# A change to a kernel

A Trainium2 kernel in raw Bass. Each change is traced through the code before it is run; then its result is given, and at the end why.

## The inputs

From the reference program:

~~~python
kernel_name = 'mk_adaln_attn_ffn_d1_seqx_r8_ce6c6a'
~~~

The reference program's inputs, by name, type and shape:

~~~text
x: float32 [32, 32, 512]
itok_B_0_15: int32 [32]
itok_B_78_3631: int32 [32]
L0_cond_weights: float32 [16, 32, 32]
L0_attn_Wq: float32 [512, 4096]
L0_attn_bq: float32 [4096]
L0_attn_Wk: float32 [512, 4096]
L0_attn_bk: float32 [4096]
L0_attn_Wv: float32 [512, 4096]
L0_attn_bv: float32 [4096]
L0_attn_Wo: float32 [4096, 512]
L0_attn_bo: float32 [512]
L0_attn_gq: float32 [4096]
L0_attn_gk: float32 [4096]
L0_cond2_log_dt: float32 [32]
L0_cond2_C: float32 [32, 64, 2]
L0_cond2_log_A_real: float32 [32, 64]
L0_cond2_A_imag: float32 [32, 64]
L0_cond2_D: float32 [32]
L0_ffn_gate: float32 [8, 16]
L0_ffn_kernel: float32 [512, 512]
L0_ffn_bias: float32 [512]
L0_ffn_lora_A: float32 [16, 32, 512]
L0_ffn_lora_B: float32 [16, 512, 32]
L0_ffn_lora_A_shared: float32 [32, 512]
L0_ffn_lora_B_shared: float32 [512, 32]
~~~

## The kernel

This version passes the check below. Parts that the changes do not touch are left out, as marked.

~~~python
from contextlib import ExitStack
import concourse.bass as bass
from concourse import mybir
F32 = mybir.dt.float32
F32R = mybir.dt.float32r
I32 = mybir.dt.int32
ALU = mybir.AluOpType
ACT = mybir.ActivationFunctionType
AX_X = mybir.AxisListType.X
P = 128
BATCH, SEQ, FEAT = 32, 32, 512
TOK = BATCH * SEQ
HEADS, HD = 32, 128
INNER = HEADS * HD
KC = FEAT // P
G = TOK // P
BPG = P // SEQ
HALF = TOK // 2
QUAD = 4
NQ = HEADS // QUAD
NCOND, NLORA, RANK = 16, 16, 32
NSTATE = 64
CL, CA = 32, FEAT // 32
PADL = P + FEAT
RMS_EPS = 1e-6
PI = 3.141592653589793
C1 = 6.28125
C2 = 0.0019350051879882812
# ... lines 29 to 34 stand in the diff
    ctx = ExitStack()
    with ctx:
        def sb(name, shape, dt=F32, scope=ctx):
            return scope.enter_context(nc.sbuf_tensor(name, shape, dt))
        def sem(name):
            return ctx.enter_context(nc.semaphore(name))
        def overlay(*lots):
            made = []
            for n, lot in enumerate(lots):
# ... lines 44 to 49 left out
        def bank(n, width=512):
            return psum[:, n * 512:n * 512 + width]
# ... lines 52 to 55 left out
        params = sb("params", [P, 9, 32])
        bo_t = sb("bo_t", [P, KC])
        gqk = sb("gqk", [P, HEADS])
# ... lines 59 to 68 left out
        PARAM = dict(bq=0, bk=1, gq=2, gk=3, bv=4, log_a=5, a_im=6, c_re=7, c_im=8)
        def param(name):
            return params[:, PARAM[name], :]
        (toep1,), (mix_hi, mix_lo) = overlay(
            [("toep1", [P, 16, 512], F32)],
            [("mix_hi", [P, KC, TOK], F32R), ("mix_lo", [P, KC, TOK], F32R)])
        (select, mix_w, cond_nat, cond_i, cond_f, onehot, prm_nat, bo_nat, bo_rev, delta, len_i, len_f, gate_b), (toep0,), (scores,) = overlay(
            [("select", [P, 4, BATCH, 32], F32), ("mix_w", [P, G, P], F32), ("cond_nat", [P, 4, 32], F32),
             ("cond_i", [P, BATCH], I32), ("cond_f", [P, BATCH], F32), ("onehot", [P, 4, BATCH], F32),
             ("prm_nat", [32, 10, P], F32), ("bo_nat", [KC, P], F32), ("bo_rev", [KC, P], F32), ("delta", [P, BPG, 32], F32),
             ("len_i", [P, BATCH], I32), ("len_f", [P, BATCH], F32), ("gate_b", [P, G, NLORA], F32)],
            [("toep0", [P, 16, 512], F32)],
            [("scores", [P, HEADS, G, 32], F32)])
        (ang, expo, mult, quarter), (acc,) = overlay(
            [("ang", [P, 67, 32], F32), ("expo", [P, 48, 32], F32), ("mult", [P, 67], F32),
             ("quarter", [P, 67], F32)],
            [("acc", [P, KC, TOK], F32)])
        (turns, prod), (k_sb, kzero), (gate_sel,), (sm_s, sm_e) = overlay(
            [("turns", [P, 32, 32], F32), ("prod", [P, 32, 32], F32)],
            [("k_sb", [CA, 32, CL], F32), ("kzero", [32, P], F32)],
            [("gate_sel", [P, 4, G, RANK], F32)],
            [("sm_s", [P, QUAD, G, 32], F32), ("sm_e", [P, QUAD, G, 32], F32)])
        (lb_nat,), (wv_raw,) = overlay([("lb_nat", [P, KC, NLORA * RANK], F32)], [("wv_raw", [P, KC, 512], F32)])
# ... lines 92 to 102 stand in the diff
             ("b_eff", [P, 2, FEAT], F32), ("b_t", [P, 4, FEAT], F32), ("ax", [2 * RANK + 1, 2, P], F32),
             ("o_stage", [P, 2, FEAT], F32), ("flip", [P, P], F32), ("las_nat", [RANK, FEAT], F32), ("lbs_nat", [P, KC, RANK], F32)],
            [("v_sb", [P, G, 512], F32), ("p_blocks", [P, QUAD, G, P], F32),
             ("attn_hi", [P, QUAD, TOK], F32R), ("attn_lo", [P, QUAD, TOK], F32R),
             ("wo_hi", [P, QUAD, FEAT], F32R), ("wo_lo", [P, QUAD, FEAT], F32R)])
        small = sb("small", [P, 16, 32])
        SM = {n: i for i, n in enumerate("log_dt dt ea xr th den rden thx ex t0 t1 er ei nr ni t2".split())}
        SM["cr2"], SM["ci2"] = SM["xr"], SM["th"]
        def sm(name, lo=0, hi=P):
            return small[lo:hi, SM[name], :]
        x_in = [sem("x_in0"), sem("x_in1")]
        cond_in, prm_in, c_in, misc_in = sem("cond_in"), sem("prm_in"), sem("c_in"), sem("misc_in")
        c_dup = sem("c_dup")
        const_ok, sel_const, delta_ok = sem("const_ok"), sem("sel_const"), sem("delta_ok")
        condf_ok, hot_ok, sel_ok = sem("condf_ok"), sem("hot_ok"), sem("sel_ok")
        zero_ok = sem("zero_ok")
        prm_mm, prm_ok = sem("prm_mm"), sem("prm_ok")
        mixw_mm, mixw_ok = sem("mixw_mm"), sem("mixw_ok")
        mix_mm, mixhi_ok, mixlo_ok = sem("mix_mm"), sem("mixhi_ok"), sem("mixlo_ok")
        gqk_ok = sem("gqk_ok")
        w_in = [sem("w_in0"), sem("w_in1")]
# ... lines 124 to 130 stand in the diff
        wv_in, wo_in = sem("wv_in"), sem("wo_in")
        wvhi_ok, wvlo_ok, wohi_ok, wolo_ok = sem("wvhi_ok"), sem("wvlo_ok"), sem("wohi_ok"), sem("wolo_ok")
        v_mm, v_ok, pv_mm, ahi_ok, alo_ok = (sem(n) for n in ("v_mm", "v_ok", "pv_mm", "ahi_ok", "alo_ok"))
        wo_mm, acc_ok = sem("wo_mm"), sem("acc_ok")
        blocks_zero, soft, e_ok, p_ok = sem("blocks_zero"), sem("soft"), sem("e_ok"), sem("p_ok")
        toep_in0, toep_in1, lb_in, la_in, ffn_in, sh_in = (sem(n) for n in ("toep_in0", "toep_in1", "lb_in", "la_in", "ffn_in", "sh_in"))
        bias_in, flip_ok, xrev_ok = sem("bias_in"), sem("flip_ok"), sem("xrev_ok")
        gatep_ok, gsel_ok, mask_ok = sem("gatep_ok"), sem("gsel_ok"), sem("mask_ok")
        x2p_ok, bt_mm, bt_ok, sh_mm, sh_ok = (sem(n) for n in ("x2p_ok", "bt_mm", "bt_ok", "sh_mm", "sh_ok"))
        ae_mm, ae_ok, be_mm, be_ok, be_in = (sem(n) for n in ("ae_mm", "ae_ok", "be_mm", "be_ok", "be_in"))
        conv_mm, y_ok, ax_one, ax_mm, ax_ok = (sem(n) for n in ("conv_mm", "y_ok", "ax_one", "ax_mm", "ax_ok"))
        out_mm, out_ok = sem("out_mm"), sem("out_ok")
        out_dma = [sem("out_dma0"), sem("out_dma1")]
# ... lines 144 to 148 left out
        def every_partition(ap, n, parts=P):
            return bass.AP(ap.tensor, 0, [[0, parts], [1, n]])
        def repeat(ap, axis, n):
            dims = [list(d) for d in ap.ap]
            dims.insert(axis, [0, n])
            return bass.AP(ap.tensor, ap.offset, dims)
        def backwards(ap):
            dims = [list(d) for d in ap.ap]
            n = dims[-1][1]
            dims[-1] = [-1, n]
            return bass.AP(ap.tensor, ap.offset + n - 1, dims)
        def chunks_backwards(tile):
# ... lines 161 to 166 stand in the diff
            sp.dma_start(x_nat[:, 0:4, :], x_rows[:, 0:4, :]).then_inc(x_in[0], 16)
            def load_qk(h, slot):
                for m in range(2):
                    sp.dma_start(w_raw[:, slot, m], wqk_cols[m][:, :, bass.ds(h * HD, HD)]).then_inc(w_in[slot], 16)
            load_qk(0, 0)
            sp.dma_start(x_nat[:, 4:8, :], x_rows[:, 4:8, :]).then_inc(x_in[1], 16)
            load_qk(1, 1)
            with sp.Fori(1, HEADS // 2) as i:
# ... lines 175 to 177 left out
            def load_v(t):
                sp.dma_start(wv_raw[:], wv_cols[:, :, bass.ds(t * 512, 512)]).then_inc(wv_in, 16)
            def load_o(t):
                sp.dma_start(wo_raw[:], wo_rows[:, bass.ds(t * QUAD, QUAD), :]).then_inc(wo_in, 16)
# ... lines 182 to 193 left out
            sp.dma_start(toep0[:], bass.AP(kpad.tensor, 1, [[1, P], [PADL, 16], [1, 512]])).then_inc(toep_in0, 16)
# ... lines 195 to 200 left out
            sp.dma_start(toep1[:], bass.AP(kpad.tensor, 16 * PADL + 1, [[1, P], [PADL, 16], [1, 512]])).then_inc(toep_in1, 16)
# ... lines 202 to 205 left out
            for g in range(G):
                sp.dma_start(lora_b_t[2 * RANK:2 * RANK + 1, g, :], every_partition(ffn_b, FEAT, 1)).then_inc(bias_in, 16)
            sp.wait_ge(be_ok, 2)
            for g in range(G):
                sp.dma_start(lora_b_t[RANK:2 * RANK, g, :], b_eff[quadrant(g % 4), g // 4, :]).then_inc(be_in, 16)
# ... lines 211 to 216 left out
        def _(pool):
            gp = nc.gpsimd
            for j in range(4):
                gp.iota(rowgrp[quadrant(j), :], [[4, 4]], base=j, channel_multiplier=0,
# ... lines 221 to 227 left out
            gp.tensor_tensor(delta[:, 0:2, :], delta[:, 0:2, :], delta[:, 2:4, :], ALU.add).then_inc(delta_ok, 1)
            pool.wait_ge(delta_ok, 3)
            gp.tensor_tensor(delta32[:], delta[:, 0, :], delta[:, 1, :], ALU.add).then_inc(delta_ok, 1)
# ... lines 231 to 235 left out
            for part in range(2):
                src = prm_nat[:, 9, :].rearrange("h (n two) -> h n two", two=2)[:, :, part]
                gp.tensor_copy(prm_nat[:, 7 + part, :].rearrange("h (d n) -> h d n", d=2),
                               repeat(src, 1, 2)).then_inc(c_dup, 1)
# ... lines 240 to 242 left out
            gp.memset(sumsq[:], 0.0).then_inc(zero_ok, 1)
            pool.wait_ge(misc_in, 64)
            count = [0]
            def step(ins):
                count[0] += 1
                ins.then_inc(ssm, 1)
                pool.wait_ge(ssm, count[0])
# ... lines 250 to 253 left out
            last.then_inc(mask_ok, 1)
            for j in range(4):
                gp.tensor_copy(gate_p[quadrant(j), :, :],
                               gate_b[quadrant(j), :, j::4].rearrange("p b k -> p k b")).then_inc(gatep_ok, 1)
                pool.wait_ge(gatep_ok, j + 1)
            pool.wait_ge(prm_ok, 1)
            gp.tensor_tensor(gqk[:], param("gq"), param("gk"), ALU.mult).then_inc(gqk_ok, 1)
            pool.wait_ge(mix_mm, G)
            for g in range(G):
                row = x_nat[:, g, :].rearrange("p (c n) -> p c n", n=P)
                tmp = turns[:, 0:16, :].rearrange("p a b -> p (a b)")
                step(gp.tensor_copy(tmp, x_nat[:, g, :]))
                step(gp.tensor_copy(row, backwards(tmp.rearrange("p (c n) -> p c n", n=P))))
            gp.memset(sm("t2"), 0.0).then_inc(xrev_ok, 1)
            gp.iota(mult[:, 0:32], [[1, 32]], base=0, channel_multiplier=0, allow_small_or_imprecise_dtypes=True)
            gp.iota(mult[:, 32:64], [[0, 2], [32, 16]], base=0, channel_multiplier=0, allow_small_or_imprecise_dtypes=True)
            gp.memset(mult[:, 64:66], 1.0)
            step(gp.memset(mult[:, 66:67], 0.5))
            step(gp.memset(quarter[:], 0.0))
# ... lines 273 to 286 stand in the diff
                k, pr, an = turns[:, 0:b - a, :], prod[:, 0:b - a, :], ang[:, a:b, :]
                qt = repeat(quarter[:, a:b], 2, 32)
                step(gp.tensor_scalar(k, an, 1.0 / (2 * PI), None, ALU.mult))
                step(gp.tensor_tensor(k, k, qt, ALU.add))
                step(gp.tensor_scalar(k, k, MAGIC, None, ALU.add))
                step(gp.tensor_scalar(k, k, -MAGIC, None, ALU.add))
                for part in (C1, C2, C3):
                    step(gp.tensor_scalar(pr, k, -part, None, ALU.mult))
                    step(gp.tensor_tensor(an, an, pr, ALU.add))
# ... lines 296 to 303 stand in the diff
            step(gp.tensor_tensor(sm("er"), sm("t0"), cos_th, ALU.mult))
            step(gp.tensor_tensor(sm("t1"), sin_half, sin_half, ALU.mult))
            step(gp.tensor_scalar(sm("t1"), sm("t1"), -2.0, None, ALU.mult))
            step(gp.tensor_tensor(sm("er"), sm("er"), sm("t1"), ALU.add))
            step(gp.tensor_tensor(sm("ei"), sm("ex"), sin_th, ALU.mult))
            step(gp.tensor_tensor(sm("t0"), sm("ei"), param("a_im"), ALU.mult))
            step(gp.tensor_tensor(sm("t1"), sm("er"), sm("ea"), ALU.mult))
            step(gp.tensor_tensor(sm("nr"), sm("t0"), sm("t1"), ALU.subtract))
# ... lines 312 to 318 stand in the diff
            step(gp.tensor_scalar(sm("ni"), sm("ni"), -1.0, None, ALU.mult))
            step(gp.tensor_tensor(sm("t0"), param("c_re"), sm("nr"), ALU.mult))
            step(gp.tensor_tensor(sm("t1"), param("c_im"), sm("ni"), ALU.mult))
            step(gp.tensor_tensor(sm("cr2"), sm("t0"), sm("t1"), ALU.subtract))
            step(gp.tensor_tensor(sm("t0"), param("c_re"), sm("ni"), ALU.mult))
            step(gp.tensor_tensor(sm("t1"), param("c_im"), sm("nr"), ALU.mult))
            step(gp.tensor_tensor(sm("ci2"), sm("t0"), sm("t1"), ALU.add))
# ... lines 326 to 329 left out
            step(gp.tensor_tensor(expo[:, 0:32, :], expo[:, 0:32, :], ang[:, 0:32, :], ALU.mult))
            for cols, coeff in ((slice(32, 48), "ei"), (slice(48, 64), "er")):
                step(gp.tensor_tensor(ang[:, cols, :], ang[:, cols, :], expo[:, 32:48, :], ALU.mult))
                step(gp.tensor_tensor(ang[:, cols, :], ang[:, cols, :], repeat(sm(coeff), 1, 16), ALU.mult))
            gp.tensor_tensor(ang[:, 32:48, :], ang[:, 32:48, :], ang[:, 48:64, :], ALU.add).then_inc(tab_ok, 1)
            gp.memset(kzero[:], 0.0).then_inc(kern_d, 1)
# ... lines 336 to 341 stand in the diff
                last = gp.tensor_tensor(gate_sel[:, c, :, :], repeat(gate_p[:, c, :], 2, RANK),
                                        repeat(delta32[:], 1, G), ALU.mult)
            last.then_inc(gsel_ok, 1)
            pool.wait_ge(gsel_ok, 1)
            pool.wait_ge(wo_mm, G * NQ)
# ... lines 347 to 353 left out
        def _(pe):
            mm = nc.tensor.matmul
            def product3(out, terms):
                last = None
                for n, (lh, ll, rh, rl) in enumerate(terms):
                    mm(out, lh, rh, start=(n == 0), stop=False)
                    mm(out, lh, rl, start=False, stop=False)
                    last = mm(out, ll, rh, start=False, stop=(n == len(terms) - 1))
                return last
# ... lines 363 to 370 left out
            for g in range(G):
                for c in range(4):
                    last = mm(bank(1)[:, 32 * g:32 * g + 32], select[:, c, BPG * g:BPG * g + BPG, :],
# ... lines 374 to 376 left out
            for g in range(G):
                pe.wait_ge(x_in[g // 4], 16)
                if g >= 6:
                    pe.wait_ge(mixlo_ok, g - 5)
                for c in range(KC):
# ... lines 382 to 399 stand in the diff
                        product3(bank(2 * m + n),
                                 [(w_hi[:, slot, m, c, :], w_lo[:, slot, m, c, :],
# ... lines 402 to 408 stand in the diff
            head_qk(1, 1)
            with pe.Fori(1, HEADS // 2 - 1) as i:
                for j in range(2):
                    head_qk(i * 2 + j, j)
            head_qk(HEADS - 2, 0)
            pe.wait_ge(tab_ok, 1)
            for h in range(SEQ):
                last = mm(bank(6, 1024)[0:CA, CL * h:CL * h + CL], ang[:, 32:48, h], expo[:, 0:CL, h],
# ... lines 417 to 423 stand in the diff
                product3(bank(g % 2),
                         [(mix_hi[:, c, P * g:P * g + P], mix_lo[:, c, P * g:P * g + P],
                           wv_hi[:, c, :], wv_lo[:, c, :]) for c in range(KC)]).then_inc(v_mm, 1)
            def attend(t, first=False):
                pe.wait_ge(p_ok, t + 1)
                pe.wait_ge(v_ok, t * G + G)
                for u in range(8):
                    h, half = u // 2, u % 2
                    if not (first and u < 4):
                        pe.wait_ge(alo_ok, t * 8 + (u - 3))
                    for g in range(4 * half, 4 * half + 4):
                        last = mm(bank(2 + u % 4)[:, P * (g % 4):P * (g % 4) + P],
                                  v_sb[:, g, HD * h:HD * h + HD], p_blocks[:, h, g, :], start=True, stop=True)
                    last.then_inc(pv_mm, 1)
            def project(t, first=False):
                pe.wait_ge(wolo_ok, t + 1)
                pe.wait_ge(alo_ok, t * 8 + 8)
                for u in range(8):
                    c, half = u // 2, u % 2
                    if not (first and u < 2):
                        pe.wait_ge(acc_ok, t * 8 + (u - 1))
                    tok = slice(HALF * half, HALF * half + HALF)
                    product3(bank(6 + u % 2),
                             [(wo_hi[:, h, P * c:P * c + P], wo_lo[:, h, P * c:P * c + P],
                               attn_hi[:, h, tok], attn_lo[:, h, tok]) for h in range(QUAD)]).then_inc(wo_mm, 1)
            pe.wait_ge(q_ok, 2 * HEADS)
            pe.wait_ge(wvlo_ok, 1)
            value_group(0, 0, free=False)
            value_group(0, 1, free=False)
            pe.wait_ge(sum_ok, 2 * HEADS)
            pe.wait_ge(kern_ok, 1)
# ... lines 455 to 461 stand in the diff
            for g in range(2, G):
                value_group(0, g)
# ... lines 464 to 469 stand in the diff
                    pe.wait_ge(xt_ok, u - 3)
                for g in range(4 * half, 4 * half + 4):
                    last = nc.tensor.transpose(bank(2 + u % 4)[:, P * (g % 4):P * (g % 4) + P],
                                               x_nat[:, g, P * c:P * c + P], ident[:, :])
                last.then_inc(xt_mm, 1)
            pe.wait_ge(xt_ok, 8)
            attend(0, first=True)
# ... lines 477 to 479 left out
            project(0, first=True)
# ... lines 481 to 504 left out
            for c in range(KC):
                for k in range(4):
                    last = mm(bank(6 + c // 2)[:, 256 * (c % 2):256 * (c % 2) + 256],
# ... lines 508 to 510 left out
            for n in range(2):
                for k in range(4):
                    last = mm(bank(n), gate_sel[:, k, 4 * n:4 * n + 4, :], b_t[:, k, :], start=(k == 0), stop=(k == 3))
            last.then_inc(be_mm, 1)
            pe.wait_ge(x2p_ok, KC)
            for s in range(SEQ):
# ... lines 517 to 525 left out
                for d in range(KC):
                    last = mm(bank(2 + (s // 4) % 2)[:, P * (s % 4) + 32 * d:P * (s % 4) + P],
# ... lines 528 to 531 left out
            def down(g):
                if g >= 2:
                    pe.wait_ge(ax_ok, g - 1)
                for c in range(KC):
                    last = mm(bank(4 + g % 2)[0:2 * RANK, 0:P], lora_a_t[:, c, g, :],
                              y_t[:, c, BPG * g:BPG * g + BPG, :], start=(c == 0), stop=(c == KC - 1))
# ... lines 538 to 544 left out
            for g in range(G):
# ... lines 546 to 548 left out
                for c in range(KC):
                    mm(o, y_t[:, c, BPG * g:BPG * g + BPG, :], ffn_sb[:, c, :], start=(c == 0), stop=False,
                       skip_group_check=True)
                for c in range(KC):
                    mm(o[:, P * c:P * c + P], acc[:, c, P * g:P * g + P], flip[:, :], start=False, stop=False,
# ... lines 554 to 561 left out
                mm(o, ax[:, g % 2, :], lora_b_t[:, g, :], start=False, stop=True,
                   skip_group_check=True).then_inc(out_mm, 1)
        @block.scalar
        def _(act):
            sc = nc.scalar
            spacer = act.alloc_register("spacer")
            def here(index):
                if isinstance(index, int):
                    return index
                act.reg_mov(spacer, index)
                return act.snap(spacer, min_val=0, max_val=HEADS - 1)
# ... lines 573 to 575 left out
            for n, v in enumerate((bq, bk, gq, gk, bv)):
                act.dma_start(prm_nat[:, n, :], v.rearrange("(h d) -> h d", d=HD)).then_inc(prm_in, 16)
            for n, v in ((5, log_a), (6, a_im)):
# ... lines 579 to 581 left out
            act.dma_start(small[:, SM["log_dt"], :], every_partition(log_dt, 32)).then_inc(misc_in, 16)
            act.dma_start(len_i[:], every_partition(lengths, BATCH)).then_inc(misc_in, 16)
            act.dma_start(gate_b[:].rearrange("p b n -> p (b n)"), every_partition(gate, G * NLORA)).then_inc(misc_in, 16)
            act.dma_start(d_row[:], every_partition(ssm_d, 32, 1)).then_inc(misc_in, 16)
            act.wait_ge(prm_mm, 1)
            sc.activation(params[:].rearrange("p n h -> p (n h)"), bank(0, 288), ACT.Copy)
            sc.activation(bo_t[:], bank(0)[:, 320:320 + KC], ACT.Copy).then_inc(prm_ok, 1)
            def split_hi(h, slot):
                for m in range(2):
                    last = sc.activation(w_hi[:, slot, m].rearrange("p c n -> p (c n)"),
                                         w_raw[:, slot, m].rearrange("p c n -> p (c n)"), ACT.Copy)
                last.then_inc(whi_ok, 1)
            act.wait_ge(w_in[0], 32)
            split_hi(0, 0)
            for g in range(G):
# ... lines 597 to 606 stand in the diff
                    if not first:
                        act.wait_ge(k_mm, h * 2)
                    split_hi(h + 1, 1 - slot)
# ... lines 610 to 631 stand in the diff
                    head(i * 2 + 1, 1, w_count=i * 32 + 64)
            head(0, 0, first=True, w_count=32)
            head(1, 1, w_count=64)
# ... lines 635 to 642 stand in the diff
            act.wait_ge(kern_mm, 1)
            act.wait_ge(kern_d, 1)
            sc.activation(k_sb[:].rearrange("a h c -> a (h c)"), bank(6, 1024)[0:CA, :], ACT.Copy).then_inc(kern_ok, 1)
            act.wait_ge(wv_in, 16)
# ... lines 647 to 652 stand in the diff
            def exp_scores(t):
                act.wait_ge(soft, t * 6 + 3)
                sc.activation(sm_e[:], sm_s[:], ACT.Exp).then_inc(e_ok, 1)
            def attn_out(t):
                for u in range(8):
                    h, half = u // 2, u % 2
                    act.wait_ge(pv_mm, t * 8 + (u + 1))
                    at = here(t * QUAD + h)
                    sc.activation(attn_hi[:, h, HALF * half:HALF * half + HALF], bank(2 + u % 4), ACT.Identity,
                                  bias=params[:, PARAM["bv"], bass.ds(at, 1)]).then_inc(ahi_ok, 1)
            def split_o(t):
                act.wait_ge(wo_in, t * 16 + 16)
                sc.activation(chunks_backwards(wo_hi), wo_raw[:].rearrange("p h (c n) -> p (h c) n", n=P),
                              ACT.Copy).then_inc(wohi_ok, 1)
            def split_v(t):
                act.wait_ge(wv_in, t * 16 + 16)
                act.wait_ge(v_mm, t * G)
                sc.activation(wv_hi[:].rearrange("p c n -> p (c n)"), wv_raw[:].rearrange("p c n -> p (c n)"),
                              ACT.Copy).then_inc(wvhi_ok, 1)
# ... lines 672 to 674 left out
            sc.activation(var_k[:], inv_norm[:], ACT.Sqrt).then_inc(std_ok, 1)
# ... lines 676 to 681 left out
            for u in range(8):
# ... lines 683 to 686 left out
                sc.activation(acc[:, c, HALF * half:HALF * half + HALF], bank(2 + u % 4), ACT.Identity,
# ... lines 688 to 704 left out
            for n in range(2):
                act.wait_ge(acc_ok, 8 * (NQ - 1) + 2 * n + 2)
                sc.activation(x2p[:, :, n, :], acc[:, n, :].rearrange("p (b s) -> p s b", s=SEQ),
                              ACT.Copy).then_inc(x2p_ok, 1)
            for c in range(4):
                act.wait_ge(bt_mm, c + 1)
                sc.activation(b_t[:, c, :], bank(c), ACT.Copy).then_inc(bt_ok, 1)
            act.wait_ge(sh_mm, 1)
            for c in range(KC):
                sc.activation(lora_a_t[:, c, :, 0:RANK], repeat(bank(4)[:, RANK * c:RANK * c + RANK], 1, G),
                              ACT.Copy).then_inc(sh_ok, 1)
            sc.activation(lora_b_t[0:RANK, :, :], repeat(bank(5)[0:RANK, :], 1, G), ACT.Copy).then_inc(sh_ok, 1)
            for g in range(G):
# ... lines 718 to 720 left out
                sc.activation(o_stage[:, g % 2, :], bank(6 + g % 2), ACT.Copy).then_inc(out_ok, 1)
        @block.vector
        def _(dve):
# ... lines 724 to 737 left out
            def split_lo(h, slot):
                dve.wait_ge(whi_ok, h + 1)
                for m in range(2):
                    last = v.tensor_tensor(w_lo[:, slot, m].rearrange("p c n -> p (c n)"),
                                           w_raw[:, slot, m].rearrange("p c n -> p (c n)"),
                                           w_hi[:, slot, m].rearrange("p c n -> p (c n)").bitcast(F32), ALU.subtract)
# ... lines 744 to 746 left out
            for b in range(BPG):
                last = v.tensor_copy(mix_w[quadrant(b), :, quadrant(b)],
                                     bank(1, 256)[quadrant(b), :].rearrange("p (g d) -> p g d", g=G))
            last.then_inc(mixw_ok, 1)
            split_lo(0, 0)
            for g in range(G):
                tok = slice(P * g, P * g + P)
                dve.wait_ge(mixhi_ok, g + 1)
                v.tensor_tensor(mix_lo[:, :, tok], bank(2 + g % 6).rearrange("p (c t) -> p c t", c=KC),
# ... lines 756 to 765 stand in the diff
                    if not first:
                        dve.wait_ge(k_mm, h * 2)
# ... lines 768 to 793 stand in the diff
                    head(i * 2 + j, j)
            head(HEADS - 2, 0)
            def split_v(t, parts=(0, 1, 2, 3)):
                if 0 in parts:
                    dve.wait_ge(wvhi_ok, t + 1)
                for c in parts:
                    last = v.tensor_tensor(wv_lo[:, c, :], wv_raw[:, c, :], wv_hi[:, c, :].bitcast(F32), ALU.subtract)
# ... lines 801 to 803 left out
            head(HEADS - 1, 1, last_head=True)
            extract(HEADS - 1)
            dve.wait_ge(vk_mm, 1)
            for b in range(BPG):
                src = bank(6, 1024)[quadrant(b), :].rearrange("p (g k) -> p g k", g=G)[:, :, quadrant(b)]
                v.tensor_scalar(var_k[quadrant(b)], src, 1.0 / INNER, RMS_EPS, ALU.mult, ALU.add).then_inc(var_ok, 1)
            dve.wait_ge(vq_mm, 1)
            v.tensor_scalar(var_q[:], bank(2, G), 1.0 / INNER, RMS_EPS, ALU.mult, ALU.add).then_inc(var_ok, 1)
# ... lines 812 to 817 left out
            v.reciprocal(tmp, var_k[:]).then_inc(norm, 1)
# ... lines 819 to 821 left out
            v.tensor_tensor(tmp, tmp, var_k[:], ALU.add).then_inc(norm, 1)
# ... lines 823 to 825 left out
            v.reciprocal(inv_norm[:], tmp).then_inc(norm, 1)
            dve.wait_ge(norm, 6)
            def flat(tile):
                return tile[:].rearrange("p h g k -> p (h g) k")
            def soft_max(t):
                src = scores[:].rearrange("p h g k -> p (h g k)")[:, bass.ds(t * (QUAD * G * 32), QUAD * G * 32)]
                v.tensor_tensor(sm_s[:].rearrange("p h g k -> p h (g k)"),
                                src.rearrange("p (h n) -> p h n", h=QUAD),
                                repeat(inv_norm[:].rearrange("p g k -> p (g k)"), 1, QUAD), ALU.mult).then_inc(soft, 1)
                dve.wait_ge(soft, t * 6 + 1)
                v.tensor_reduce(row_max[:], flat(sm_s), AX_X, ALU.max).then_inc(soft, 1)
                dve.wait_ge(soft, t * 6 + 2)
                v.tensor_tensor(flat(sm_s), flat(sm_s), repeat(row_max[:], 2, 32), ALU.subtract).then_inc(soft, 1)
            def soft_norm(t):
                dve.wait_ge(e_ok, t + 1)
                v.tensor_reduce(row_sum[:], flat(sm_e), AX_X, ALU.add).then_inc(soft, 1)
                dve.wait_ge(soft, t * 6 + 4)
                v.reciprocal(row_inv[:], row_sum[:]).then_inc(soft, 1)
                dve.wait_ge(soft, t * 6 + 5)
                v.tensor_tensor(flat(sm_e), flat(sm_e), repeat(row_inv[:], 2, 32), ALU.mult).then_inc(soft, 1)
                dve.wait_ge(soft, t * 6 + 6)
                dve.wait_ge(pv_mm, t * 8) if not isinstance(t, int) or t > 0 else None
                for b in range(BPG):
# ... lines 849 to 854 stand in the diff
            split_v(1)
            def attn_out(t):
                for u in range(8):
                    h, half = u // 2, u % 2
                    tok = slice(HALF * half, HALF * half + HALF)
                    dve.wait_ge(ahi_ok, t * 8 + (u + 1))
                    v.scalar_tensor_tensor(attn_lo[:, h, tok], bank(2 + u % 4),
                                           params[:, PARAM["bv"], bass.ds(t * QUAD + h, 1)],
                                           attn_hi[:, h, tok].bitcast(F32), ALU.add, ALU.subtract).then_inc(alo_ok, 1)
            def split_o(t):
                dve.wait_ge(wohi_ok, t + 1)
                v.tensor_tensor(chunks_backwards(wo_lo), wo_raw[:].rearrange("p h (c n) -> p (h c) n", n=P),
                                chunks_backwards(wo_hi).bitcast(F32), ALU.subtract).then_inc(wolo_ok, 1)
            def accumulate(t, units, first=False):
                for u in units:
                    c, half = u // 2, u % 2
                    dve.wait_ge(wo_mm, t * 8 + (u + 1))
                    if not first:
                        dve.wait_ge(acc_ok, t * 8 + (u - 7))
                    part = acc[:, c, HALF * half:HALF * half + HALF]
                    v.tensor_tensor(part, bank(6 + u % 2), part, ALU.add).then_inc(acc_ok, 1)
            def quad(t, first=False, split=True):
# ... lines 877 to 880 left out
                accumulate(t, (0, 1, 2), first)
                for c in range(KC):
                    if split:
                        split_v(t + 2, (c,))
                    accumulate(t, (3 + c,), first)
                accumulate(t, (7,), first)
            dve.wait_ge(xt_ok, 8)
            quad(0, first=True)
# ... lines 889 to 905 left out
            dve.wait_ge(mask_ok, 1)
            for u in range(8):
                dve.wait_ge(conv_mm, u + 1)
                for c in range(KC):
                    src = bank(2 + u % 2).rearrange("p (s c b) -> p s c b", s=4, c=KC)[:, :, c, :]
                    last = v.tensor_tensor(y_t[:, c, :, 4 * u:4 * u + 4].rearrange("p b s -> p s b"), src,
# ... lines 912 to 918 left out
_INS = [("x", "x", (TOK, FEAT), F32), ("cond_idx", "itok_B_0_15", (BATCH,), I32),
        ("lengths", "itok_B_78_3631", (BATCH,), I32), ("cond_w", "L0_cond_weights", (NCOND, 32, 32), F32),
        ("wq", "L0_attn_Wq", (FEAT, INNER), F32), ("bq", "L0_attn_bq", (INNER,), F32),
        ("wk", "L0_attn_Wk", (FEAT, INNER), F32), ("bk", "L0_attn_bk", (INNER,), F32),
        ("wv", "L0_attn_Wv", (FEAT, INNER), F32), ("bv", "L0_attn_bv", (INNER,), F32),
        ("wo", "L0_attn_Wo", (INNER, FEAT), F32), ("bo", "L0_attn_bo", (FEAT,), F32),
        ("gq", "L0_attn_gq", (INNER,), F32), ("gk", "L0_attn_gk", (INNER,), F32),
        ("log_dt", "L0_cond2_log_dt", (SEQ,), F32), ("ssm_c", "L0_cond2_C", (SEQ, NSTATE, 2), F32),
        ("log_a", "L0_cond2_log_A_real", (SEQ, NSTATE), F32), ("a_im", "L0_cond2_A_imag", (SEQ, NSTATE), F32),
        ("ssm_d", "L0_cond2_D", (SEQ,), F32), ("gate", "L0_ffn_gate", (G, NLORA), F32),
        ("ffn_w", "L0_ffn_kernel", (FEAT, FEAT), F32), ("ffn_b", "L0_ffn_bias", (FEAT,), F32),
# ... lines 930 to 945 left out
~~~

## The check

Each version is built for the chip and then run in the instruction-level simulator with its race detector on. The run must end, and the outputs must be finite and agree with the reference within bounds. A version can fail by a data race, a semaphore race, a deadlock, NaN or inf, wrong values, a read of memory that it has not written, or a refusal by the build. The simulator fills memory that was never written with NaN and refuses most reads of bytes that still belong to an earlier tile.

## Change 1, to the kernel above

~~~diff
--- before.py
+++ after.py
@@ -29,6 +29,8 @@
 C3 = 2 * PI - C1 - C2
 MAGIC = 12582912.0
 PI_F32 = 3.1415925
+LN2_HI, LN2_LO = 0.693359375, -2.12194440e-4
+EXP_COEFFS = [1 / 5040, 1 / 720, 1 / 120, 1 / 24, 1 / 6, 1 / 2, 1.0, 1.0]
 def build_program(nc, x, cond_idx, lengths, cond_w, wq, bq, wk, bk, wv, bv, wo, bo, gq, gk,
                   log_dt, ssm_c, log_a, a_im, ssm_d, gate, ffn_w, ffn_b, lora_a, lora_b,
                   lora_as, lora_bs, kpad, out):
@@ -92,11 +94,12 @@
         (la_nat,), (wv_hi,) = overlay([("la_nat", [P, 4, FEAT], F32)], [("wv_hi", [P, KC, 512], F32R)])
         (ffn_sb,), (wv_lo,) = overlay([("ffn_sb", [P, KC, FEAT], F32)], [("wv_lo", [P, KC, 512], F32R)])
         wo_raw = sb("wo_raw", [P, QUAD, FEAT])
-        ((w_hi, w_lo, sq, qk_sb, x_nat, sumsq, w_raw),
+        ((w_hi, w_lo, sq, q_sb, qk_hi, qk_lo, x_nat, sumsq, w_raw),
          (x2p, y_t, lora_a_t, lora_b_t, b_eff, b_t, ax, o_stage, flip, las_nat, lbs_nat),
          (v_sb, p_blocks, attn_hi, attn_lo, wo_hi, wo_lo)) = overlay(
             [("w_hi", [P, 2, 2, KC, HD], F32R), ("w_lo", [P, 2, 2, KC, HD], F32R),
-             ("sq", [P, 2, 2, TOK], F32), ("qk_sb", [P, 2, 2, TOK], F32), ("x_nat", [P, G, FEAT], F32),
+             ("sq", [P, 2, TOK], F32), ("q_sb", [P, TOK], F32), ("qk_hi", [P, 2, TOK], F32R),
+             ("qk_lo", [P, 2, TOK], F32R), ("x_nat", [P, G, FEAT], F32),
              ("sumsq", [P, 2, TOK], F32), ("w_raw", [P, 2, 2, KC, HD], F32)],
             [("x2p", [P, SEQ, KC, BATCH], F32), ("y_t", [P, KC, BATCH, SEQ], F32),
              ("lora_a_t", [P, KC, G, 2 * RANK], F32), ("lora_b_t", [2 * RANK + 1, G, FEAT], F32),
@@ -124,7 +127,8 @@
         whi_ok, wlo_ok = sem("whi_ok"), sem("wlo_ok")
         q_mm, k_mm, s_mm = sem("q_mm"), sem("k_mm"), sem("s_mm")
         q_sq, k_sq, q_ok, k_ok, s_ok, sum_ok = (sem(n) for n in ("q_sq", "k_sq", "q_ok", "k_ok", "s_ok", "sum_ok"))
-        exp_ok, ssm, rden_ok, ang_ok, fn_ok, tab_ok = (sem(n) for n in ("exp_ok", "ssm", "rden_ok", "ang_ok", "fn_ok", "tab_ok"))
+        qhi_ok, qlo_ok, klo_ok, s_act = sem("qhi_ok"), sem("qlo_ok"), sem("klo_ok"), sem("s_act")
+        ssm, ang_ok, fn_ok, tab_ok = (sem(n) for n in ("ssm", "ang_ok", "fn_ok", "tab_ok"))
         kern_mm, kern_ok, kern_d, kpad_out = sem("kern_mm"), sem("kern_ok"), sem("kern_d"), sem("kpad_out")
         vk_mm, vq_mm, var_ok, std_ok, norm = (sem(n) for n in ("vk_mm", "vq_mm", "var_ok", "std_ok", "norm"))
         xt_mm, xt_ok = sem("xt_mm"), sem("xt_ok")
@@ -161,6 +165,11 @@
             return backwards(tile[:].rearrange("p h (c n) -> p (h c) n", n=P))
         def quadrant(b):
             return slice(32 * b, 32 * b + 32)
+        def score_block(b):
+            return bank(4, 1024)[quadrant(b), :].rearrange("p (g k) -> p g k", g=G)[:, :, quadrant(b)]
+        def scores_of(h):
+            flat = scores[:].rearrange("p h g k -> p (h g k)")[:, bass.ds(h * (G * 32), G * 32)]
+            return lambda b: flat[quadrant(b), :].rearrange("p (g k) -> p g k", g=G)
         block = ctx.enter_context(nc.Block())
         @block.sync
         def _(sp):
@@ -273,14 +282,35 @@
             step(gp.memset(quarter[0:64, 0:32], 0.25))
             step(gp.memset(quarter[:, 48:64], 0.25))
             step(gp.memset(quarter[:, 65:66], 0.25))
-            pool.wait_ge(exp_ok, 2)
+            def exp_in_place(x, k, poly):
+                step(gp.tensor_scalar(x, x, 88.0, -87.0, ALU.min, ALU.max))
+                step(gp.tensor_scalar(k, x, 1.4426950408889634, None, ALU.mult))
+                step(gp.tensor_scalar(k, k, MAGIC, None, ALU.add))
+                step(gp.tensor_scalar(k, k, -MAGIC, None, ALU.add))
+                for part in (LN2_HI, LN2_LO):
+                    step(gp.tensor_scalar(poly, k, -part, None, ALU.mult))
+                    step(gp.tensor_tensor(x, x, poly, ALU.add))
+                step(gp.tensor_scalar(poly, x, EXP_COEFFS[0], EXP_COEFFS[1], ALU.mult, ALU.add))
+                for coeff in EXP_COEFFS[2:]:
+                    step(gp.tensor_tensor(poly, poly, x, ALU.mult))
+                    step(gp.tensor_scalar(poly, poly, coeff, None, ALU.add))
+                step(gp.tensor_scalar(k, k, 127.0, None, ALU.add))
+                step(gp.tensor_scalar(k.bitcast(I32), k, 8388608.0, None, ALU.mult))
+                step(gp.tensor_tensor(x, poly, k, ALU.mult))
+            step(gp.tensor_copy(sm("dt"), sm("log_dt")))
+            exp_in_place(sm("dt"), sm("t0"), sm("t1"))
+            step(gp.tensor_copy(sm("ea"), param("log_a")))
+            exp_in_place(sm("ea"), sm("t0"), sm("t1"))
             step(gp.tensor_tensor(sm("t0"), sm("ea"), sm("dt"), ALU.mult))
             step(gp.tensor_scalar(sm("xr"), sm("t0"), -1.0, None, ALU.mult))
             step(gp.tensor_tensor(sm("th"), param("a_im"), sm("dt"), ALU.mult))
             step(gp.tensor_tensor(sm("t0"), sm("ea"), sm("ea"), ALU.mult))
             step(gp.tensor_tensor(sm("t1"), param("a_im"), param("a_im"), ALU.mult))
             step(gp.tensor_tensor(sm("den"), sm("t0"), sm("t1"), ALU.add))
-            gp.memset(sm("t2"), 0.0).then_inc(rden_ok, 1)
+            step(gp.memset(sm("t2"), -1.0))
+            step(gp.tensor_tensor(sm("rden"), sm("den"), sm("t2"), ALU.pow))
+            step(gp.tensor_copy(sm("ex"), sm("xr")))
+            exp_in_place(sm("ex"), sm("t0"), sm("t1"))
             step(gp.tensor_tensor(ang[:], repeat(mult[:], 2, 32), repeat(sm("th"), 1, 67), ALU.mult))
             step(gp.tensor_tensor(expo[:], repeat(mult[:, 0:48], 2, 32), repeat(sm("xr"), 1, 48), ALU.mult))
             for a, b in ((0, 32), (32, 64), (64, 67)):
@@ -296,8 +326,10 @@
                 step(gp.tensor_scalar(pr, qt, 2 * PI, None, ALU.mult))
                 step(gp.tensor_tensor(an, an, pr, ALU.add))
                 step(gp.tensor_scalar(an, an, PI_F32, -PI_F32, ALU.min, ALU.max))
+            for a, b in ((0, 32), (32, 48)):
+                exp_in_place(expo[:, a:b, :], turns[:, 0:b - a, :], prod[:, 0:b - a, :])
             gp.memset(sm("t2"), 0.0).then_inc(ang_ok, 1)
-            pool.wait_ge(fn_ok, 4)
+            pool.wait_ge(fn_ok, 2)
             sin_th, cos_th, sin_half = ang[:, 64, :], ang[:, 65, :], ang[:, 66, :]
             step(gp.tensor_scalar(sm("t0"), sm("ex"), 1.0, None, ALU.add))
             step(gp.tensor_tensor(sm("t0"), sm("t0"), sm("thx"), ALU.mult))
@@ -312,7 +344,6 @@
             step(gp.tensor_tensor(sm("t0"), sm("er"), param("a_im"), ALU.mult))
             step(gp.tensor_tensor(sm("t1"), sm("ei"), sm("ea"), ALU.mult))
             step(gp.tensor_tensor(sm("ni"), sm("t0"), sm("t1"), ALU.add))
-            pool.wait_ge(rden_ok, 2)
             step(gp.tensor_scalar(sm("t2"), sm("rden"), 2.0, None, ALU.mult))
             step(gp.tensor_tensor(sm("nr"), sm("nr"), sm("t2"), ALU.mult))
             step(gp.tensor_tensor(sm("ni"), sm("ni"), sm("t2"), ALU.mult))
@@ -336,6 +367,7 @@
             pool.wait_ge(kern_ok, 1)
             gp.tensor_tensor(k_sb[0:1, :, 0], k_sb[0:1, :, 0], d_row[:, :], ALU.add).then_inc(kern_d, 1)
             pool.wait_ge(sum_ok, 2 * HEADS)
+            pool.wait_ge(s_mm, HEADS)
             gp.memset(p_blocks[:], 0.0).then_inc(blocks_zero, 1)
             pool.wait_ge(p_ok, NQ)
             for c in range(4):
@@ -382,18 +414,20 @@
                     last = mm(bank(2 + g % 6)[:, P * c:P * c + P], x_nat[:, g, P * c:P * c + P],
                               mix_w[:, g, :], start=True, stop=True)
                 last.then_inc(mix_mm, 1)
-            def head_scores(h, slot):
-                pe.wait_ge(q_ok, h * 2 + 2)
-                pe.wait_ge(k_ok, h * 2 + 2)
+            def head_scores(h):
+                pe.wait_ge(qlo_ok, h + 1)
+                pe.wait_ge(klo_ok, h * 2 + 2)
                 if not (isinstance(h, int) and h < 1):
                     pe.wait_ge(s_ok, h)
+                    pe.wait_ge(s_act, h)
                 for g in range(G):
-                    last = mm(bank(4, 1024)[:, P * g:P * g + P], qk_sb[:, slot, 0, P * g:P * g + P],
-                              qk_sb[:, slot, 1, P * g:P * g + P], start=True, stop=True)
+                    tok = slice(P * g, P * g + P)
+                    last = product3(bank(4, 1024)[:, tok], [(qk_hi[:, 0, tok], qk_lo[:, 0, tok],
+                                                             qk_hi[:, 1, tok], qk_lo[:, 1, tok])])
                 last.then_inc(s_mm, 1)
             def head_qk(h, slot, first=False):
                 pe.wait_ge(wlo_ok, h + 1)
-                for m, (done, free) in enumerate(((q_mm, q_ok), (k_mm, k_ok))):
+                for m, (done, free) in enumerate(((q_mm, q_ok), (k_mm, klo_ok))):
                     for n in range(2):
                         if not first:
                             pe.wait_ge(free, h * 2 + (n - 1))
@@ -402,7 +436,7 @@
                                    mix_hi[:, c, HALF * n:HALF * n + HALF], mix_lo[:, c, HALF * n:HALF * n + HALF])
                                   for c in range(KC)]).then_inc(done, 1)
                         if m == 0 and n == 0 and not first:
-                            head_scores(h - 1, 1 - slot)
+                            head_scores(h - 1)
             pe.wait_ge(mixlo_ok, G)
             pe.wait_ge(prm_ok, 1)
             head_qk(0, 0, first=True)
@@ -417,7 +451,7 @@
                           start=True, stop=True)
             last.then_inc(kern_mm, 1)
             head_qk(HEADS - 1, 1)
-            head_scores(HEADS - 1, 1)
+            head_scores(HEADS - 1)
             def value_group(t, g, free=True):
                 if free:
                     pe.wait_ge(v_ok, t * G + (g - 1))
@@ -455,7 +489,7 @@
             for n in range(2):
                 last = mm(bank(6 + n), ones[:, :], sumsq[:, 1, HALF * n:HALF * n + HALF], start=True, stop=True)
             last.then_inc(vk_mm, 1)
-            pe.wait_ge(k_ok, 2 * HEADS)
+            pe.wait_ge(klo_ok, 2 * HEADS)
             for g in range(G):
                 last = mm(bank(2)[:, g:g + 1], sumsq[:, 0, P * g:P * g + P], ones[:, 0:1], start=True, stop=True)
             last.then_inc(vq_mm, 1)
@@ -464,6 +498,7 @@
             pe.wait_ge(xrev_ok, 1)
             pe.wait_ge(var_ok, 5)
             pe.wait_ge(s_ok, HEADS)
+            pe.wait_ge(s_act, HEADS)
             for u in range(8):
                 c, half = u // 2, u % 2
                 if u >= 4:
@@ -597,10 +632,6 @@
                 act.wait_ge(mix_mm, g + 1)
                 sc.activation(mix_hi[:, :, P * g:P * g + P],
                               bank(2 + g % 6).rearrange("p (c t) -> p c t", c=KC), ACT.Copy).then_inc(mixhi_ok, 1)
-            act.wait_ge(misc_in, 64)
-            act.wait_ge(prm_ok, 1)
-            sc.activation(sm("dt"), sm("log_dt"), ACT.Exp).then_inc(exp_ok, 1)
-            sc.activation(sm("ea"), param("log_a"), ACT.Exp).then_inc(exp_ok, 1)
             def head(h, slot, first=False, last_head=False, w_count=None):
                 if not last_head:
                     act.wait_ge(w_in[1 - slot], w_count)
@@ -610,22 +641,33 @@
                 for n in range(2):
                     tok = slice(HALF * n, HALF * n + HALF)
                     act.wait_ge(q_mm, h * 2 + n + 1)
-                    if n == 0 and not (isinstance(h, int) and h < 2):
-                        act.wait_ge(sum_ok, h * 2 - 2)
+                    if n == 0 and not first:
+                        act.wait_ge(sum_ok, h * 2 - 1)
                     at = here(h)
-                    sc.activation(sq[:, slot, 0, tok], bank(n), ACT.Square,
+                    sc.activation(sq[:, 0, tok], bank(n), ACT.Square,
                                   bias=params[:, PARAM["bq"], bass.ds(at, 1)]).then_inc(q_sq, 1)
+                if not first:
+                    act.wait_ge(s_mm, h)
+                    if isinstance(h, int) and h == 1:
+                        act.wait_ge(mask_ok, 1)
+                        act.wait_ge(gatep_ok, 4)
+                    dst = scores_of(here(h - 1))
+                    for b in (2, 3):
+                        last = sc.activation(dst(b), score_block(b), ACT.Copy)
+                    last.then_inc(s_act, 1)
                 for n in range(2):
                     tok = slice(HALF * n, HALF * n + HALF)
                     act.wait_ge(k_mm, h * 2 + n + 1)
+                    if n == 0 and not first:
+                        act.wait_ge(sum_ok, h * 2)
                     at = here(h)
-                    sc.activation(sq[:, slot, 1, tok], bank(2 + n), ACT.Square,
+                    sc.activation(sq[:, 1, tok], bank(2 + n), ACT.Square,
                                   bias=params[:, PARAM["bk"], bass.ds(at, 1)]).then_inc(k_sq, 1)
-                    if n == 0 and not (isinstance(h, int) and h < 2):
-                        act.wait_ge(s_mm, h - 1)
-                    at = here(h)
-                    sc.activation(qk_sb[:, slot, 1, tok], bank(2 + n), ACT.Identity,
+                    sc.activation(qk_hi[:, 1, tok], bank(2 + n), ACT.Identity,
                                   bias=params[:, PARAM["bk"], bass.ds(at, 1)]).then_inc(k_ok, 1)
+                    if n == 0:
+                        act.wait_ge(q_ok, h * 2 + 2)
+                        sc.activation(qk_hi[:, 0, :], q_sb[:], ACT.Copy).then_inc(qhi_ok, 1)
             def heads(lo, hi):
                 with act.Fori(lo, hi) as i:
                     head(i * 2, 0, w_count=i * 32 + 32)
@@ -635,8 +677,6 @@
             heads(1, 8)
             act.wait_ge(ang_ok, 1)
             sc.activation(sm("thx"), sm("xr"), ACT.Tanh, scale=0.5).then_inc(fn_ok, 1)
-            sc.activation(sm("ex"), sm("xr"), ACT.Exp).then_inc(fn_ok, 1)
-            sc.activation(expo[:], expo[:], ACT.Exp).then_inc(fn_ok, 1)
             sc.activation(ang[:], ang[:], ACT.Sin).then_inc(fn_ok, 1)
             heads(8, HEADS // 2 - 1)
             head(HEADS - 2, 0, w_count=16 * HEADS)
@@ -647,6 +687,10 @@
             sc.activation(wv_hi[:].rearrange("p c n -> p (c n)"), wv_raw[:].rearrange("p c n -> p (c n)"),
                           ACT.Copy).then_inc(wvhi_ok, 1)
             head(HEADS - 1, 1, last_head=True)
+            act.wait_ge(s_mm, HEADS)
+            for b in (2, 3):
+                last = sc.activation(scores_of(HEADS - 1)(b), score_block(b), ACT.Copy)
+            last.then_inc(s_act, 1)
             def value_out(t, g):
                 act.wait_ge(v_mm, t * G + (g + 1))
                 sc.activation(v_sb[:, g, :], bank(g % 2), ACT.Copy).then_inc(v_ok, 1)
@@ -756,10 +800,9 @@
                                 mix_hi[:, :, tok].bitcast(F32), ALU.subtract).then_inc(mixlo_ok, 1)
             def extract(h):
                 dve.wait_ge(s_mm, h + 1)
-                dst = scores[:].rearrange("p h g k -> p (h g k)")[:, bass.ds(h * (G * 32), G * 32)]
-                for b in range(BPG):
-                    src = bank(4, 1024)[quadrant(b), :].rearrange("p (g k) -> p g k", g=G)[:, :, quadrant(b)]
-                    last = v.tensor_copy(dst[quadrant(b), :].rearrange("p (g k) -> p g k", g=G), src)
+                dst = scores_of(h)
+                for b in (0, 1):
+                    last = v.tensor_copy(dst(b), score_block(b))
                 last.then_inc(s_ok, 1)
             def head(h, slot, first=False, last_head=False):
                 if not last_head:
@@ -768,26 +811,35 @@
                     split_lo(h + 1, 1 - slot)
                 for n in range(2):
                     tok = slice(HALF * n, HALF * n + HALF)
+                    if n == 0 and not first:
+                        dve.wait_ge(qhi_ok, h)
+                        dve.wait_ge(qlo_ok, h)
                     dve.wait_ge(q_sq, h * 2 + n + 1)
-                    if n == 0 and not (isinstance(h, int) and h < 2):
-                        dve.wait_ge(s_mm, h - 1)
-                    v.tensor_scalar(qk_sb[:, slot, 0, tok], bank(n), params[:, PARAM["bq"], bass.ds(h, 1)],
+                    v.tensor_scalar(q_sb[:, tok], bank(n), params[:, PARAM["bq"], bass.ds(h, 1)],
                                     gqk[:, bass.ds(h, 1)], ALU.add, ALU.mult).then_inc(q_ok, 1)
                     if n == 0 and not first:
                         if isinstance(h, int) and h == 1:
                             dve.wait_ge(mask_ok, 1)
                             dve.wait_ge(gatep_ok, 4)
                         extract(h - 1)
-                for m, done in enumerate((q_sq, k_sq)):
-                    if m == 1:
-                        dve.wait_ge(done, h * 2 + 2)
-                    if not first:
-                        dve.wait_ge(sum_ok, h * 2 + (m - 1))
-                    v.tensor_tensor(sumsq[:, m, :], sumsq[:, m, :], sq[:, slot, m, :], ALU.add).then_inc(sum_ok, 1)
+                if not first:
+                    dve.wait_ge(sum_ok, h * 2 - 1)
+                v.tensor_tensor(sumsq[:, 0, :], sumsq[:, 0, :], sq[:, 0, :], ALU.add).then_inc(sum_ok, 1)
+                for n in range(2):
+                    tok = slice(HALF * n, HALF * n + HALF)
+                    dve.wait_ge(k_ok, h * 2 + n + 1)
+                    v.scalar_tensor_tensor(qk_lo[:, 1, tok], bank(2 + n), params[:, PARAM["bk"], bass.ds(h, 1)],
+                                           qk_hi[:, 1, tok].bitcast(F32), ALU.add, ALU.subtract).then_inc(klo_ok, 1)
+                    if n == 0:
+                        dve.wait_ge(qhi_ok, h + 1)
+                        v.tensor_tensor(qk_lo[:, 0, :], q_sb[:], qk_hi[:, 0, :].bitcast(F32),
+                                        ALU.subtract).then_inc(qlo_ok, 1)
+                if not first:
+                    dve.wait_ge(sum_ok, h * 2)
+                dve.wait_ge(k_sq, h * 2 + 2)
+                v.tensor_tensor(sumsq[:, 1, :], sumsq[:, 1, :], sq[:, 1, :], ALU.add).then_inc(sum_ok, 1)
             dve.wait_ge(gqk_ok, 1)
             head(0, 0, first=True)
-            dve.wait_ge(rden_ok, 1)
-            v.reciprocal(sm("rden"), sm("den")).then_inc(rden_ok, 1)
             head(1, 1)
             with dve.Fori(1, HEADS // 2 - 1) as i:
                 for j in range(2):
@@ -849,6 +901,7 @@
                     last = v.transpose(p_blocks[quadrant(b), :, :, quadrant(b)].rearrange("p h g q -> p (h g) q"),
                                        sm_e[quadrant(b)].rearrange("p h g k -> p (h g) k"))
                 last.then_inc(p_ok, 1)
+            dve.wait_ge(s_act, HEADS)
             soft_max(0)
             dve.wait_ge(blocks_zero, 1)
             soft_norm(0)
~~~

### Trace

1. Hunks in order.
- Constants LN2_HI/LN2_LO and EXP_COEFFS.
- Overlay lot 1: sq loses its slot axis, and qk_sb becomes q_sb, qk_hi, qk_lo.
- Semaphores qhi_ok, qlo_ok, klo_ok, s_act come; exp_ok and rden_ok go.
- Helpers score_block and scores_of.
- Pool: exp_in_place, pow reciprocal, fn_ok target 2, an s_mm wait before the p_blocks memset.
- PE: head_scores uses product3; k banks are freed by klo_ok; waits on s_act.
- ACT: early Exp block removed, head rewritten (score quadrants 2 and 3, qk_hi), two late Exps removed, tail copy.
- DVE: extract takes quadrants 0 and 1, head rewritten, reciprocal removed, s_act wait before soft_max(0).

2. Overlay offsets, taking each lot to be packed in order (the helper's body is left out).
New lot 1 in KiB: w_hi 0-8, w_lo 8-16, sq 16-24, q_sb 24-28, qk_hi 28-36, qk_lo 36-44, x_nat 44-60, sumsq 60-68, w_raw 68-76. It was 80 before.
Lot 3: v_sb 0-16, p_blocks 16-32, attn_hi 32-48, attn_lo 48-64, wo_hi 64-72, wo_lo 72-80. No space grows.

3. Which overlaps are new?
- p_blocks now covers the q half of qk_hi (28-32), which PE reads in the last scores. The memset waits `pool.wait_ge(s_mm, HEADS)` as well as sum_ok 64. s_mm 32 implies qlo_ok 32, hence the last q_sb reads.
- attn_hi covers x_nat 44-48. ACT writes it after pv_mm, and PE issues attend(0) after the transposes and `pe.wait_ge(xt_ok, 8)`.
- attn_lo covers sumsq 60-64; its readers vk_mm and vq_mm precede pv_mm on PE.
- wo_hi covers sumsq 64-68, as it did before, and now w_raw 68-72. The last w_raw reader is split_lo(31), in DVE head(30) ahead of that head's sums. ACT head(31) waits sum_ok 62 at its k part, before any split_o. Closed.
- Lot 2 (76 KiB) lies wholly under lot 3, so its order against lot 1 goes through lot 3.

4. Could the head loop deadlock? Head 0: PE does q0, q1, k0, k1 with no frees. ACT squares both q halves. DVE writes q_sb twice (q_ok 1, 2), then the q sum (sum_ok 1).
ACT k0: Square, Identity (k_ok 1), waits q_ok 2, then qhi_ok 1. DVE: klo_ok 1, qlo_ok 1, k_ok 2, klo_ok 2, sum_ok 2.
Head 1: PE q0 needs q_ok 1, then head_scores(0) needs qlo_ok 1 and klo_ok 2, giving s_mm 1; q1 needs q_ok 2. ACT q needs sum_ok 1, then s_mm 1, giving s_act 1. DVE n=0 needs qhi_ok 1, qlo_ok 1, q_sq 3; extract(0) needs s_mm 1. None of these needs a later item.
Head 16: PE scores(15) needs qlo_ok 16, klo_ok 32, s_ok 15, s_act 15, all finished in head 15 or at its extraction of head 14.
Head 31 leaves scores(31), s_act 32 and s_ok 32, consumed by PE before the transposes. No cycle appears.

5. Are single buffers reused too early?
- sq[:,0]: ACT waits sum_ok 2h-1, the q sum of h-1. sq[:,1]: sum_ok 2h, the k sum of h-1.
- q_sb: DVE waits qhi_ok h and qlo_ok h.
- qk_hi: ACT has waited s_mm h before both writes; s_mm h implies qlo_ok h and klo_ok 2h, so DVE's reads are over too.
- qk_lo: extract(h-1) waits s_mm h on DVE before either write.
- The q sum needs q_sq 2h+2, waited at n=1. The k sum waits k_sq 2h+2.
- qlo reads q_sb after qhi_ok h+1, which follows q_ok 2h+2.

6. PSUM. The k bank is read by ACT (Square, Identity), then by DVE after k_ok; PE rewrites after klo_ok 2h+(n-1), the same half of head h-1. ACT and DVE now read banks 4 and 5 at once, from partitions 64-127 and 0-63. The Trainium skill's PSUM page makes a collision a matter of bank × 32-partition quadrant and reports different quadrants of one bank running clean. PE rewrites only after both s_ok and s_act. vq into bank 2 waits klo_ok 64, and the transposes into banks 4 and 5 wait s_act 32.
In head_scores each 128-column group opens, accumulates three products and closes before the next opens in that bank, so a later start cannot spoil an open sum.

7. Do ACT's writes to scores hit older tiles? At h=1 ACT waits mask_ok and gatep_ok 4, as DVE does, and has already waited every mix_mm, which covers mix_w and select. The dynamic index goes through here(h-1), snapped before use; both copies are issued before the spacer moves again. In the loops h-1 runs 1 to 28, inside 0..31. The reader, soft_max(0), waits s_act 32.

8. Removed waits. ACT lost prm_ok, yet reads params as a bias it wrote itself. Is that read still ordered? Its first such read follows q_mm 1, and PE runs `pe.wait_ge(prm_ok, 1)` before head_qk(0). It is ordered by that path. misc_in matters for log_dt, now read by Pool after `pool.wait_ge(misc_in, 64)`; log_a is read after Pool's prm_ok wait. fn_ok has exactly two increments left, Tanh and Sin.

9. Pool exp numbers. Clamping to [-87, 88] gives k from -126 to 127, so k+127 is 1 to 254 and times 2^23 reaches 2130706432, below 2^31 and exact in fp32. LN2_HI+LN2_LO is 0.6931472. EXP_COEFFS is the degree-7 Taylor series with six multiply-add rounds after the first; with |r| ≤ 0.35 its error is about 1e-8. Each instruction goes through step. The int32 store is in place at equal width, then read as fp32.
Scratch: t0 and t1 are dead at each call; turns and prod are free after the angle reduction, with widths 32 and 16 fitting. The expo blocks 0:32 and 32:48 cover all 48.
rden = den^(-1): t2 is set to -1 and stepped first, den is a sum of squares with ea > 0. The Trainium skill does not say whether pow is legal on GpSimd; the operands are SBUF fp32.

10. Legality elsewhere. scalar_tensor_tensor has one PSUM and one SBUF tensor, the form attn_lo already has. All score matmul operands are F32R. hi·hi + hi·lo + lo·hi keeps nearly fp32 precision. Semaphores grow by two.

11. Weighing: no fault was followed to an end. The riskiest new access is the p_blocks memset over the live q half of qk_hi, closed by `pool.wait_ge(s_mm, HEADS)`. The remaining doubts are pow on Pool and how strictly the checker treats two engines in one bank. The forecast is that it passes.

Verdict before the run: it passes the check (chance of passing: 80 in 100).

### Result

The version passed the check.

## Why change 1 passed

A near version failed with a data race:

~~~text
RaceCondition: Single-core race (core 0)
WRITE(p_blocks) without proper synchronization with prior op READ(qk_hi) which is PE instruction #2388, but this WRITE is only synchronized with PE instructions through #2386.
Prior Instruction I-1300 :  PE Matmult out=[dt.float32@psum_set+2048:[[4096, 128], [1, 128]]] in=[dt.float32r@qk_lo_set+1024:[[2048, 128], [1, 128]], dt.float32r@qk_hi_set:[[2048, 128], [1, 128]]] start_tensor_calc=False stop_tensor_calc=False tile_size=(128, 128) tile_position=(0, 0) 
Current Instruction I-672 :  PL Memset wait:S[sum_ok]>=64 out=[dt.float32@p_blocks_set:[[4096, 128], [1, 4096]]] mode=Const constant=0  update:S[blocks_zero]++1
~~~

From that version to this one:

~~~diff
--- before.py
+++ after.py
@@ -368,4 +368,5 @@
             gp.tensor_tensor(k_sb[0:1, :, 0], k_sb[0:1, :, 0], d_row[:, :], ALU.add).then_inc(kern_d, 1)
             pool.wait_ge(sum_ok, 2 * HEADS)
+            pool.wait_ge(s_mm, HEADS)
             gp.memset(p_blocks[:], 0.0).then_inc(blocks_zero, 1)
             pool.wait_ge(p_ok, NQ)
~~~

The riskiest point is the new overlay. Lot 1 in order gives `w_hi` 0–8 KiB, `w_lo` 8–16, `sq` 16–24, `q_sb` 24–28 and `qk_hi` 28–36; `p_blocks` spans 16–32, so Pool's memset now lands on the q half of `qk_hi`. Before the change `sq` filled 16–32, `qk_sb` began at 32, and `pool.wait_ge(sum_ok, 2 * HEADS)` was enough, since those sums are the last reads of `sq`.

Now it is not. `sum_ok` 64 follows `k_sq` 64, hence `k_mm` 64, but PE issues `head_scores(HEADS - 1)` after those products, and DVE waits for that `s_mm` only in `extract(HEADS - 1)`, after the sum.

The near version, without `pool.wait_ge(s_mm, HEADS)`, shows it: the memset, waiting `sum_ok` >= 64, was ordered with PE only through #2386, while #2388 reads `qk_hi_set` with `qk_lo_set+1024`, the second product of group 0.

The deciding rule, from the code and the message, is that a write over overlaid bytes that another engine reads needs a wait reached only after their last reader. `s_mm` rises on the last score matmul of a head; the Trainium skill's TensorE page says matmuls complete in program order, so 32 covers every score read. What the near version would do on a chip is not run.

The trace in hindsight. The forecast was right. Steps 2 and 3 decided it: step 2 laid the lots out, and step 3 saw `p_blocks` over 28–32 KiB and closed that with `pool.wait_ge(s_mm, HEADS)`, the line the near version lacks.



Step 2 assumes lots packed in order, since the `overlay` body is left out; the near message agrees. Step 3 passes over `attn_hi` on `qk_hi` 32–36 and `qk_lo` 36–44, which the same `pv_mm` order covers.

The pass settles, for the build and simulator only, that `ALU.pow` on Pool and the two engines in banks 4 and 5 are accepted. Neither is shown on the chip, though the PSUM page reports different quadrants of one bank running clean.

To carry over. When a change resizes buffers inside an overlay, lay out every lot in bytes again and, for each later write, find the last reader of the bytes now beneath it; a wait that covered the old neighbour may not cover the new one.
